# A change to a kernel

A Trainium2 kernel in raw Bass. Each change is traced through the code before it is run; then its result is given, and at the end why.

## The inputs

From the reference program:

~~~python
kernel_name = 'mk_gnn_ffn_d2_gnn_r32_12fd2e'
~~~

The reference program's inputs, by name, type and shape:

~~~text
x: float32 [3125, 256]
src: int32 [50000]
dst: int32 [50000]
L0_gnn_W1: float32 [256, 256]
L0_gnn_b1: float32 [256]
L0_gnn_W2: float32 [256, 256]
L0_gnn_b2: float32 [256]
L0_ffn_W_fx: float32 [256, 512]
L0_ffn_b_fx: float32 [512]
L0_ffn_W_x: float32 [256, 512]
L0_ffn_b_x: float32 [512]
L0_ffn_W_slice: float32 [64, 64]
L0_ffn_b_slice: float32 [64]
L0_ffn_W_q: float32 [64, 64]
L0_ffn_W_k: float32 [64, 64]
L0_ffn_W_v: float32 [64, 64]
L0_ffn_W_out: float32 [512, 256]
L0_ffn_b_out: float32 [256]
L0_ffn_temperature: float32 [1, 8, 1, 1]
L1_gnn_Wq: float32 [256, 256]
L1_gnn_bq: float32 [256]
L1_gnn_Wk: float32 [256, 256]
L1_gnn_bk: float32 [256]
L1_gnn_Wv: float32 [256, 256]
L1_gnn_bv: float32 [256]
L1_gnn_Wp: float32 [256, 256]
L1_gnn_bp: float32 [256]
L1_gnn_ln_g: float32 [256]
L1_gnn_ln_b: float32 [256]
L1_gnn_W1: float32 [1024, 256]
L1_gnn_b1: float32 [1024]
L1_gnn_W2: float32 [256, 1024]
L1_gnn_b2: float32 [256]
L1_ffn_router_w: float32 [32, 256]
L1_ffn_router_b: float32 [32]
L1_ffn_W1: float32 [32, 256, 64]
L1_ffn_b1: float32 [32, 64]
L1_ffn_W2: float32 [32, 64, 256]
L1_ffn_b2: float32 [32, 256]
~~~

## The kernel

This version passes the check below. Parts that the changes do not touch are left out, as marked.

~~~python
from contextlib import ExitStack
import numpy as np
import concourse.bass as bass
from concourse import mybir
F32 = mybir.dt.float32
BF16 = mybir.dt.bfloat16
I32 = mybir.dt.int32
U32 = mybir.dt.uint32
ALU = mybir.AluOpType
ACT = mybir.ActivationFunctionType
AX = mybir.AxisListType.X
P = 128
NODES = 3125
EDGES = 50000
C = 256
KC = C // P
TILES = -(-NODES // P)
ROWS = TILES * P
CHUNKS = -(-EDGES // P)
STEPS = CHUNKS + TILES - 1
STEP_UNROLL = 8
STEPS_RUN = -(-STEPS // STEP_UNROLL) * STEP_UNROLL
STEP_GROUPS = -(-(STEPS_RUN + 1) // P)
STEP_TABLE = STEP_GROUPS * P
ADD_LAG = 6
SPREAD_LAG = 2
PAD_DST = ROWS
U = 4
MEAN_CHUNKS = -(-CHUNKS // U) * U
SUMW = C + 1
H0, D0, G0 = 8, 64, 64
INNER = H0 * D0
H1, D1 = 8, 32
ACCW = C + H1
MLP = 4 * C
MC = MLP // P
EXPERTS, HID = 32, C // 4
EC = EXPERTS * HID // P
# ... lines 39 to 44 stand in the diff
        if begin is not None and v == 0:
            begin(i)
        for lag, body in stages:
            if isinstance(i, int) and not 0 <= i - lag < count:
                continue
            body(i - lag, (v - lag) % unroll)
    head = -(-(depth + unroll) // unroll)
    last = count // unroll
    for i in range(head * unroll):
        turn(i, i % unroll)
    with eng.Fori(head, last) as g:
        for v in range(unroll):
            turn(g * unroll + v, v)
    for i in range(last * unroll, count + depth):
        turn(i, i % unroll)
def landed(t, slot, unroll):
    return (t - slot) * (16 // unroll) + 16
class Chain:
    def __init__(self, eng, sem, start, length):
        self.eng, self.sem, self.start, self.length, self.n = eng, sem, start, length, 0
    def __call__(self, ins):
        ins.then_inc(self.sem, 1)
        self.n += 1
        assert self.n <= self.length
        self.eng.wait_ge(self.sem, self.start + self.n)
def chain(eng, sem, length, at=0):
    return lambda t: Chain(eng, sem, length * t + at, length)
WEIGHTS = ["l0_w1t", "l0_w2t", "l0_fx", "l0_slice_out", "l1_qt", "l1_kvt", "l1_pt", "l1_w1t", "l1_w2t",
           "router_t", "moe_w1", "moe_b1", "moe_w2", "moe_b2", "w_slice", "w_q", "w_k", "w_v", "b_fx_row",
           "l1_b1", "ln_g", "ln_b"]
BIASES = ["b1", "b2", "b_slice", "b_out", "bq", "bkv", "bp", "b2m", "router_b", "temperature"]
def layer_norm(dve, carry_waits, link, row, stats, mean_var, rstd, out, stats_ready, rstd_ready, count, out_ready):
    carry_waits(dve)
    link(dve.bn_stats(stats, row))
    carry_waits(dve)
    dve.bn_aggr(mean_var, stats).then_inc(stats_ready, 1)
    dve.wait_ge(stats_ready, count)
    dve.wait_ge(rstd_ready, count)
    dve.tensor_scalar(out, row, mean_var[:, 0:1], rstd, ALU.subtract, ALU.mult).then_inc(out_ready, 1)
def build(nc, a, out):
    with ExitStack() as ctx:
        def sem(name):
            return ctx.enter_context(nc.semaphore(name))
        def sb(name, shape, dt=F32):
            return ctx.enter_context(nc.sbuf_tensor(name, shape, dt))
        def dram(name, shape):
            return nc.dram_tensor(name, shape, F32, kind="Internal").ap()
        xn_dram = dram("xn_rows", (ROWS, C))
        kv_dram = dram("kv_rows", (ROWS, 2 * C))
        sums_dram = [dram(f"first_end_sums{u}", (ROWS + P, SUMW)) for u in range(U)]
        wt_dram = dram("slice_weights_t", (TILES, P, INNER))
        xn_rows = xn_dram.rearrange("(t p) c -> p t c", p=P)
        kv_rows = kv_dram.rearrange("(t p) c -> p t c", p=P)
        wt_rows = wt_dram.rearrange("t p n -> p t n")
        out_rows = out.rearrange("(t p) c -> p t c", p=P)
        s_fence = sem("fence")
        def carry_waits(eng):
            eng.sem_inc(s_fence, 1)
        def fence(eng, signal, value):
            eng.wait_ge(signal, value)
            carry_waits(eng)
        bank = [ctx.enter_context(nc.psum_tensor(f"bank{i}", [P, 512], F32)) for i in range(8)]
        x = sb("x", [P, TILES, C])
        acc = sb("acc", [P, TILES * ACCW])
        q_tab = sb("q_tab", [P, TILES * C])
        ident = sb("ident", [P, P])
        iota_row = sb("iota_row", [P, P])
        ones = sb("ones", [P, P])
        neg_half = sb("neg_half", [P, 1])
        valid = sb("valid", [P, TILES])
        src_step = sb("src_step", [P, STEP_TABLE])
        dst_step = sb("dst_step", [P, STEP_TABLE])
        acc_off = sb("acc_off", [1, STEP_TABLE + STEP_UNROLL], I32)
        q_off = sb("q_off", [1, STEP_TABLE + STEP_UNROLL], I32)
        w = {name: sb("w_" + name, list(a[name].shape)) for name in WEIGHTS}
        bias = {name: sb("b_" + name, [P, a[name].shape[1]]) for name in BIASES}
        slice_out = sb("slice_out", [P, INNER // P, C])
# ... lines 122 to 131 left out
        def normalize_stages(i):
# ... lines 133 to 136 left out
            def pool_stage(pool):
                def body(t, u):
                    fence(pool, stats_ready, base + t + 1)
                    pool.tensor_scalar(rs, mv[:, 1:2], EPS, None, ALU.add).then_inc(pool_chain, 1)
# ... lines 141 to 155 left out
        with ExitStack() as scope:
            def sc(name, shape, dt=F32):
                return scope.enter_context(nc.sbuf_tensor(name, shape, dt))
# ... lines 159 to 174 left out
            def _(sp):
# ... lines 176 to 179 left out
                for name in BIASES:
                    sp.dma_start(bias[name][:], a[name].broadcast_to((P, a[name].shape[1]))).then_inc(s_w, 16)
# ... lines 182 to 185 left out
            def _(pool):
                link = Chain(pool, s_pchain, 0, 2)
# ... lines 188 to 205 left out
            def _(dve):
                link = Chain(dve, s_dchain, 0, 8 + 3 * JR)
# ... lines 208 to 212 left out
                link(dve.tensor_scalar(tile_end[:], tile_no_i[:], float(P), float(P), ALU.mult, ALU.add))
# ... lines 214 to 221 left out
                link(dve.tensor_tensor(bound[:], bank[0][:, 0:TILES - 1], tile_no[:], ALU.add))
                for j in range(JR):
                    link(dve.tensor_scalar(passed[:], bound[:], step_no[:, j:j + 1], None, ALU.is_lt))
                    link(dve.tensor_reduce(step_tile[:, j:j + 1], passed[:], AX, ALU.add))
# ... lines 226 to 255 left out
        s_xn, s_xt, s_xtc = sem("a_xn_ready"), sem("a_xn_transposed"), sem("a_xnt_copied")
# ... lines 257 to 259 left out
        with ExitStack() as scope:
            def sc(name, shape, dt=F32):
                return scope.enter_context(nc.sbuf_tensor(name, shape, dt))
            xn = sc("a_xn", [P, 2, C])
            xnt = sc("a_xnt", [P, 2, C])
# ... lines 265 to 272 left out
            def _(sp):
                sp.dma_start(w_xt[:], a["w_xt"]).then_inc(s_wx, 16)
                sp.dma_start(b_x[:], a["b_x"]).then_inc(s_wx, 16)
                def store(t, u):
                    sp.wait_ge(s_xn, t + 1)
                    sp.dma_start(xn_rows[:, bass.ds(t, 1), :], xn[:, u:u + 1, :]).then_inc(s_store[u], 16)
                pipeline(sp, TILES, 2, [(0, store)])
# ... lines 280 to 282 left out
            def _(pool):
                pipeline(pool, TILES, 2, [(0, pool_norm(pool))])
            @block.vector
            def _(dve):
                link = Chain(dve, s_fchain, 0, 4)
                link(dve.tensor_scalar(inv_temp[:], bias["temperature"][:], 0.1, 5.0, ALU.max, ALU.min))
# ... lines 289 to 297 left out
                link(dve.tensor_tensor(b_logits[:].rearrange(per_head, h=H0), bank[2][:].rearrange(per_head, h=H0),
                                       bias["b_slice"][:].unsqueeze(1).broadcast_to((P, H0, G0)), ALU.add))
                dve.tensor_tensor(b_logits[:].rearrange(per_head, h=H0), b_logits[:].rearrange(per_head, h=H0),
                                  scale, ALU.mult).then_inc(s_fold, 1)
                dve.tensor_tensor(b1_mlp[:], bank[3][:, 0:MC], w["l1_b1"][:], ALU.add).then_inc(s_fold, 1)
# ... lines 303 to 305 left out
                link(dve.tensor_tensor(bias["b1"][:], bias["b1"][:], bias["b2"][:], ALU.add))
                dve.wait_ge(s_fold, 2 * KC + 2)
                def norm(t, u):
# ... lines 309 to 311 left out
                    link = Chain(dve, s_nchain, t, 1)
                    dve_norm(dve, link, x[:, bass.ds(t, 1), :].rearrange("p a c -> p (a c)"), xn[:, u, :], t, s_xn)
                def add(t, u):
                    dve.wait_ge(s_mm, t + 1)
                    row = x[:, bass.ds(t, 1), :].rearrange("p a c -> p (a c)")
                    link = Chain(dve, s_addchain, t, 1)
                    link(dve.tensor_tensor(row, row, bank[6 + u][:, 0:C], ALU.add))
                    dve.tensor_tensor(row, row, bias["b1"][:], ALU.add).then_inc(s_added, 1)
                pipeline(dve, TILES, 2, [(0, norm), (1, add)])
                dve.wait_ge(s_added, TILES)
            @block.scalar
            def _(act):
                def copy(t, u):
                    act.wait_ge(s_xt, t + 1)
                    if not early(t, 2):
                        act.wait_ge(s_mm, t - 1)
                    act.copy(xnt[:, u, :], bank[4 + u][:, 0:C]).then_inc(s_xtc, 1)
                pipeline(act, TILES, 2, [(0, copy)])
            @block.tensor
            def _(pe):
# ... lines 332 to 343 left out
                def turn_rows(t, u):
                    pe.wait_ge(s_xn, t + 1)
                    if not early(t, 2):
                        pe.wait_ge(s_xtc, t - 1)
                    for k in range(KC):
                        mm = pe.transpose(bank[4 + u][:, k * P:(k + 1) * P], xn[:, u, k * P:(k + 1) * P], ident[:])
                    mm.then_inc(s_xt, 1)
                def product(t, u):
# ... lines 352 to 354 left out
                    for k in range(KC):
                        mm = pe.matmul(bank[6 + u][:, 0:C], xnt[:, u, k * P:(k + 1) * P], w["l0_w1t"][:, k, :],
                                       start=(k == 0), stop=(k == KC - 1))
                    mm.then_inc(s_mm, 1)
                pipeline(pe, TILES, 2, [(0, turn_rows), (1, product)])
# ... lines 360 to 365 left out
        with ExitStack() as scope:
            def sc(name, shape, dt=F32):
                return scope.enter_context(nc.sbuf_tensor(name, shape, dt))
# ... lines 369 to 379 left out
            def _(sp):
# ... lines 381 to 390 left out
                pipeline(sp, MEAN_CHUNKS, U, [(0, load_first)])
            @block.scalar
            def _(act):
                act.wait_ge(s_cols, 32)
                def copy_total(c, u):
# ... lines 396 to 398 left out
                    act.copy(total[:, u, :], bank[u][:, 0:SUMW]).then_inc(s_total, 1)
                def fetch_index(c, u):
                    if not early(c, U):
                        act.wait_ge(s_land[u], landed(c, u, U) - 16)
                    act.copy(index[:, u:u + 1], second_cols[:, bass.ds(c, 1)]).then_inc(s_idx, 1)
                pipeline(act, MEAN_CHUNKS, U, [(0, fetch_index), (2, copy_total)])
            @block.gpsimd
            def _(pool):
# ... lines 407 to 420 left out
                def add(c, u):
# ... lines 422 to 425 left out
                    pool.indirect_dma_start(out=sums_dram[u], in_=total[:, u, :], in_offset=None,
                                            out_offset=bass.IndirectOffsetOnAxis(ap=target[:, u:u + 1], axis=0),
                                            compute_op=ALU.add).then_inc(s_add[u], 16)
                pipeline(pool, MEAN_CHUNKS, U, [(0, gather), (2, add)])
# ... lines 430 to 432 left out
            def _(dve):
# ... lines 434 to 438 left out
                def compare(c, u):
# ... lines 440 to 446 left out
                    link = Chain(dve, s_dup, 4 * c, 4)
# ... lines 448 to 451 left out
                    dve.tensor_tensor(target[:, u:u + 1], dup[:], own, ALU.add).then_inc(s_target, 1)
                pipeline(dve, MEAN_CHUNKS, U, [(0, compare)])
            @block.tensor
            def _(pe):
# ... lines 456 to 462 left out
                pipeline(pe, MEAN_CHUNKS, U, [(1, sum_equal)])
# ... lines 464 to 466 left out
        s_xn, s_xt, s_xtc = sem("b_xn_ready"), sem("b_xn_transposed"), sem("b_xnt_copied")
        s_log, s_shift, s_exp, s_wgt = sem("b_logits_ready"), sem("b_shifted"), sem("b_exp_ready"), sem("b_weights_ready")
        s_wsum, s_u, s_wt, s_wtc = sem("b_weights_summed"), sem("b_sliced"), sem("b_weights_transposed"), sem("b_wt_copied")
        s_c0, s_c1, s_c2, s_c3 = sem("b_mean_chain"), sem("b_norm_chain"), sem("b_shift_chain"), sem("b_weigh_chain")
# ... lines 471 to 474 left out
        with ExitStack() as scope:
            def sc(name, shape, dt=F32):
                return scope.enter_context(nc.sbuf_tensor(name, shape, dt))
            mean, meant = sc("b_mean", [P, 2, C]), sc("b_meant", [P, 2, C])
            xn, xnt = sc("b_xn", [P, 2, C]), sc("b_xnt", [P, 2, C])
# ... lines 480 to 487 left out
            def _(sp):
# ... lines 489 to 497 left out
                pipeline(sp, TILES, 2, [(0, load), (4, store)])
# ... lines 499 to 501 left out
            def _(pool):
                pool.memset(wsum[:], 0.0).then_inc(s_init, 1)
                pool.wait_ge(s_init, 1)
                def sum_weights(t, u):
# ... lines 506 to 508 left out
                    pool.tensor_tensor(wsum[:], wsum[:], soft_flat[:, u, :], ALU.add).then_inc(s_wsum, 1)
                pipeline(pool, TILES, 2, [(3, sum_weights), (1, pool_norm(pool))])
                pool.wait_ge(s_wsum, TILES)
            @block.vector
            def _(dve):
                def node_mean(t, u):
# ... lines 515 to 517 left out
                    link = Chain(dve, s_c0, 3 * t, 3)
                    link(dve.tensor_reduce(sums_of[:], sums[:, u, :, :].rearrange("p k w -> p w k"), AX, ALU.add))
# ... lines 520 to 523 left out
                def add_and_norm(t, u):
# ... lines 525 to 527 left out
                    link = Chain(dve, s_c1, 2 * t, 2)
                    row = x[:, bass.ds(t, 1), :].rearrange("p a c -> p (a c)")
                    link(dve.tensor_tensor(row, row, bank[1][:, 0:C], ALU.add))
                    dve_norm(dve, link, row, xn[:, u, :], t, s_xn)
                def shift(t, u):
# ... lines 533 to 536 left out
                    link = Chain(dve, s_c2, 2 * t, 2)
                    link(dve.tensor_tensor(soft_flat[:, u, :], bank[3][:], b_logits[:], ALU.add))
# ... lines 539 to 541 left out
                def weigh(t, u):
                    dve.wait_ge(s_exp, t + 1)
                    link = Chain(dve, s_c3, 3 * t, 3)
                    link(dve.tensor_reduce(hsum[:], soft[:, u, :, :], AX, ALU.add))
# ... lines 546 to 549 left out
                pipeline(dve, TILES, 2, [(3, weigh), (2, shift), (1, add_and_norm), (0, node_mean)])
            @block.scalar
            def _(act):
                def copy_wt(t, u):
# ... lines 554 to 556 left out
                    act.copy(wt[:, u, :], bank[7][:]).then_inc(s_wtc, 1)
# ... lines 558 to 560 left out
                def copy_xnt(t, u):
# ... lines 562 to 564 left out
                    act.copy(xnt[:, u, :], bank[2][:, 0:C]).then_inc(s_xtc, 1)
                def copy_meant(t, u):
# ... lines 567 to 569 left out
                    act.copy(meant[:, u, :], bank[0][:, 0:C]).then_inc(s_meantc, 1)
                pipeline(act, TILES, 2, [(3, copy_wt), (2, exponent), (1, copy_xnt), (0, copy_meant)])
            @block.tensor
            def _(pe):
                def slices(t, u):
                    pe.wait_ge(s_wgt, t + 1)
                    for m in range(INNER // P):
                        mm = pe.matmul(bank[5 + m // 2][:, (m % 2) * C:(m % 2 + 1) * C], soft_flat[:, u, m * P:(m + 1) * P],
                                       xn[:, u, :], start=(early(t, 1) and m % 2 == 0), stop=False, skip_group_check=True)
# ... lines 579 to 584 left out
                def logits(t, u):
# ... lines 586 to 588 left out
                    for k in range(KC):
                        mm = pe.matmul(bank[3][:], xnt[:, u, k * P:(k + 1) * P], w_logits[:, k, :],
                                       start=(k == 0), stop=(k == KC - 1))
                    mm.then_inc(s_log, 1)
                def project_mean(t, u):
                    pe.wait_ge(s_meantc, t + 1)
                    if not early(t, 1):
                        pe.wait_ge(s_xn, t)
# ... lines 597 to 600 left out
                def turn_xn(t, u):
                    pe.wait_ge(s_xn, t + 1)
                    if not early(t, 1):
                        pe.wait_ge(s_xtc, t)
                    for k in range(KC):
                        mm = pe.transpose(bank[2][:, k * P:(k + 1) * P], xn[:, u, k * P:(k + 1) * P], ident[:])
# ... lines 607 to 614 left out
                pipeline(pe, TILES, 2, [(3, slices), (2, logits), (1, project_mean), (1, turn_xn), (0, turn_mean)])
        s_cv, s_cp, s_ca = sem("c_vector_steps"), sem("c_tensor_steps"), sem("c_exp_ready")
        s_pack = sem("c_slice_out_packed")
        with ExitStack() as scope:
            def sc(name, shape, dt=F32):
                return scope.enter_context(nc.sbuf_tensor(name, shape, dt))
# ... lines 621 to 632 left out
            attended = acc[0:G0, H0 * C:2 * H0 * C].rearrange("p (h c) -> p h c", h=H0)
# ... lines 634 to 645 left out
            def _(dve):
                count = [0]
                def link(ins):
                    ins.then_inc(s_cv, 1)
                    count[0] += 1
                    dve.wait_ge(s_cv, count[0])
                dve.wait_ge(s_cp, T_NORM)
                link(dve.tensor_copy(norm[:], bank[0][:, 0:MI]))
                link(dve.tensor_scalar(share[:], norm[:], 1e-5, None, ALU.add))
# ... lines 655 to 675 left out
                link(dve.tensor_reduce(ssum[:], prob[:], AX, ALU.add))
# ... lines 677 to 683 left out
                for i in range(H0 // 2):
                    dve.wait_ge(s_cp, T_VOUT + 1 + i)
                    link(dve.tensor_copy(attended[:, 2 * i:2 * i + 2, :],
                                         bank[(5, 6, 7, 0)[i]][0:G0, :].rearrange("p (h c) -> p h c", h=2)))
                assert count[0] == C_LAST
# ... lines 689 to 735 left out
            def _(sp):
                sp.wait_ge(s_cv, C_LAST)
                pairs = attended.rearrange("p (m two) c -> p two m c", two=2)
# ... lines 739 to 742 left out
        s_o, s_xn, s_xt, s_xtc = sem("d_slices_ready"), sem("d_xn_ready"), sem("d_xn_transposed"), sem("d_xnt_copied")
        s_qkv, s_q, s_kv = sem("d_products_ready"), sem("d_queries_kept"), sem("d_kv_ready")
        s_c1, s_zero = sem("d_norm_chain"), sem("d_acc_zeroed")
        s_load = [sem(f"d_wt_landed{u}") for u in range(2)]
        s_store = [sem(f"d_kv_stored{u}") for u in range(2)]
        with ExitStack() as scope:
            def sc(name, shape, dt=F32):
                return scope.enter_context(nc.sbuf_tensor(name, shape, dt))
            wt = sc("d_wt", [P, 2, INNER])
            xn, xnt = sc("d_xn", [P, 2, C]), sc("d_xnt", [P, 2, C])
# ... lines 753 to 755 left out
            def _(sp):
# ... lines 757 to 760 left out
                pipeline(sp, TILES, 2, [(0, load)])
            @block.gpsimd
            def _(pool):
                pool.memset(acc[:], 0.0).then_inc(s_zero, 1)
                pipeline(pool, TILES, 2, [(0, pool_norm(pool))])
                pool.wait_ge(s_zero, 1)
            @block.vector
            def _(dve):
                def keep(t, u):
                    dve.wait_ge(s_qkv, t + 1)
                    dve.tensor_tensor(q_tab[:, bass.ds(t * C, C)], bank[4 + u][:, 0:C], bias["bq"][:], ALU.add
# ... lines 772 to 774 left out
                    dve.tensor_tensor(kv[:, u, :], bank[6 + u][:], bias["bkv"][:], ALU.add).then_inc(s_kv, 1)
                def add_and_norm(t, u):
# ... lines 777 to 779 left out
                    link = Chain(dve, s_c1, 3 * t, 3)
                    row = x[:, bass.ds(t, 1), :].rearrange("p a c -> p (a c)")
                    link(dve.tensor_tensor(row, row, bank[u][:, 0:C], ALU.add))
                    link(dve.tensor_tensor(row, row, bias["b_out"][:], ALU.add))
                    dve_norm(dve, link, row, xn[:, u, :], t, s_xn)
                pipeline(dve, TILES, 2, [(1, keep), (0, add_and_norm)])
                dve.wait_ge(s_q, TILES)
            @block.scalar
            def _(act):
                def copy_xnt(t, u):
# ... lines 790 to 792 left out
                    act.copy(xnt[:, u, :], bank[2 + u][:, 0:C]).then_inc(s_xtc, 1)
# ... lines 794 to 796 left out
                pipeline(act, TILES, 2, [(1, store), (0, copy_xnt)])
# ... lines 798 to 800 left out
            def _(pe):
                def project(t, u):
# ... lines 803 to 805 left out
                    for k in range(KC):
                        pe.matmul(bank[4 + u][:, 0:C], xnt[:, u, k * P:(k + 1) * P], w["l1_qt"][:, k, :],
                                  start=(k == 0), stop=(k == KC - 1))
                    for k in range(KC):
                        mm = pe.matmul(bank[6 + u][:], xnt[:, u, k * P:(k + 1) * P], w["l1_kvt"][:, k, :],
                                       start=(k == 0), stop=(k == KC - 1))
                    mm.then_inc(s_qkv, 1)
                def spread_slices(t, u):
                    pe.wait_ge(s_load[u], landed(t, u, 2))
                    if not early(t, 2):
                        pe.wait_ge(s_xn, t - 1)
# ... lines 817 to 820 left out
                def turn_xn(t, u):
                    pe.wait_ge(s_xn, t + 1)
                    if not early(t, 2):
                        pe.wait_ge(s_xtc, t - 1)
                    for k in range(KC):
                        mm = pe.transpose(bank[2 + u][:, k * P:(k + 1) * P], xn[:, u, k * P:(k + 1) * P], ident[:])
                    mm.then_inc(s_xt, 1)
                pipeline(pe, TILES, 2, [(1, project), (0, spread_slices), (0, turn_xn)])
# ... lines 829 to 833 left out
        with ExitStack() as scope:
            def sc(name, shape, dt=F32):
                return scope.enter_context(nc.sbuf_tensor(name, shape, dt))
# ... lines 837 to 847 left out
            def _(pool):
# ... lines 849 to 855 left out
                pipeline(pool, STEPS_RUN, E, [(0, gather)])
            @block.scalar
            def _(act):
# ... lines 859 to 863 left out
                def copy_onehot_t(s, u):
# ... lines 865 to 867 left out
                    act.copy(onehot_t[:, u % M, :], bank[u % 2][:, 0:P]).then_inc(s_ohc, 1)
                def fetch_index(s, u):
                    if not early(s, E):
                        fence(act, s_land[u], landed(s, u, E) - 16)
                    act.copy(index[:, u:u + 1], src_step[:, bass.ds(s, 1)]).then_inc(s_idx, 1)
                pipeline(act, STEPS_RUN, E, [(0, fetch_index), (3, exponent), (1, copy_onehot_t)])
            @block.vector
            def _(dve):
                heads = "p (h d) -> p h d"
                offsets = []
                def load_offsets(i):
                    offsets[:] = nc.values_load_multi_w_load_instructions(
                        acc_off[0:1, bass.ds(i, E)], engines=(mybir.EngineType.DVE,), min_val=0,
                        max_val=(TILES - 1) * ACCW)[1]
                def make_onehot(s, u):
                    if not early(s, E):
                        dve.wait_ge(s_sum, s - (E - 1))
                    dve.tensor_scalar(onehot[:, u, :], iota_row[:], dst_step[:, bass.ds(s, 1)], None,
                                      ALU.is_equal).then_inc(s_oh, 1)
                def product(s, u):
                    dve.wait_ge(s_qe, s + 1)
                    dve.wait_ge(s_land[u], landed(s, u, E))
                    dve.scalar_tensor_tensor(out=prod[:, u % 2, :], in0=bank[2 + u % 2][:, 0:C], scalar=float(D1) ** -0.5,
                                             in1=kv[:, u, 0:C], op0=ALU.mult, op1=ALU.mult).then_inc(s_prod, 1)
                def scores(s, u):
                    dve.wait_ge(s_prod, s + 1)
                    dve.tensor_reduce(score[:, u % M, :], prod[:, u % 2, :].rearrange(heads, h=H1), AX, ALU.add
                                      ).then_inc(s_c, 1)
                def clip(s, u):
                    dve.wait_ge(s_c, s + 1)
                    dve.tensor_scalar(score[:, u % M, :], score[:, u % M, :], 10.0, -10.0, ALU.min, ALU.max
                                      ).then_inc(s_clip, 1)
                def message(s, u):
                    dve.wait_ge(s_exp, s + 1)
                    dve.tensor_tensor(msg[:, u % M, 0:C].rearrange(heads, h=H1), kv[:, u, C:2 * C].rearrange(heads, h=H1),
                                      msg[:, u % M, C:ACCW].unsqueeze(2).broadcast_to((P, H1, D1)), ALU.mult
                                      ).then_inc(s_msg, 1)
                def accumulate(s, u):
                    dve.wait_ge(s_sum, s + 1)
                    if not early(s, 1):
                        dve.wait_ge(s_acc, s)
                    row = acc[:, bass.ds(offsets[(u + ADD_LAG) % E], ACCW)]
                    dve.tensor_tensor(row, row, bank[4 + u % 2][:, 0:ACCW], ALU.add).then_inc(s_acc, 1)
                pipeline(dve, STEPS_RUN, E, [(3, product), (4, message), (3, scores), (0, make_onehot), (3, clip),
                                             (ADD_LAG, accumulate)], load_offsets)
                dve.wait_ge(s_acc, STEPS_RUN)
            @block.tensor
            def _(pe):
                offsets = []
                def load_offsets(i):
                    offsets[:] = nc.values_load_multi_w_load_instructions(
                        q_off[0:1, bass.ds(i, E)], engines=(mybir.EngineType.PE,), min_val=0, max_val=(TILES - 1) * C)[1]
                def turn_onehot(s, u):
                    pe.wait_ge(s_oh, s + 1)
                    if not early(s, 2):
                        pe.wait_ge(s_ohc, s - 1)
                    pe.transpose(bank[u % 2][:, 0:P], onehot[:, u, :], ident[:]).then_inc(s_oht, 1)
                def spread_queries(s, u):
                    pe.wait_ge(s_ohc, s + 1)
                    if not early(s, 2):
                        pe.wait_ge(s_prod, s - 1)
                    pe.matmul(bank[2 + u % 2][:, 0:C], onehot_t[:, u % M, :],
                              q_tab[:, bass.ds(offsets[(u + SPREAD_LAG) % E], C)], start=True, stop=True
                              ).then_inc(s_qe, 1)
                def sum_messages(s, u):
                    pe.wait_ge(s_msg, s + 1)
                    if not early(s, 2):
                        pe.wait_ge(s_acc, s - 1)
                    pe.matmul(bank[4 + u % 2][:, 0:ACCW], onehot[:, u, :], msg[:, u % M, :], start=True, stop=True
                              ).then_inc(s_sum, 1)
                pipeline(pe, STEPS_RUN, E, [(5, sum_messages), (SPREAD_LAG, spread_queries), (1, turn_onehot)],
                         load_offsets)
        pool_norm1, dve_norm1 = normalize_stages(0)
        pool_norm2, dve_norm2 = normalize_stages(1)
        pool_norm3, dve_norm3 = normalize_stages(2)
        s_wv, s_wvt, s_wvtc, s_y = sem("f_attended_ready"), sem("f_attended_transposed"), sem("f_attended_t_copied"), sem("f_y_ready")
        s_feat, s_hn, s_hnt, s_hntc = sem("f_features_ready"), sem("f_hn_ready"), sem("f_hn_transposed"), sem("f_hnt_copied")
        s_hid, s_gelu, s_down = sem("f_hidden_ready"), sem("f_gelu_ready"), sem("f_down_ready")
        s_xn, s_xnt, s_xntc = sem("g_xn_ready"), sem("g_xn_transposed"), sem("g_xnt_copied")
        s_route, s_pick, s_pickt, s_picktc = sem("g_router_ready"), sem("g_pick_ready"), sem("g_pick_transposed"), sem("g_pick_t_copied")
        s_eh, s_relu, s_eo = sem("g_expert_hidden_ready"), sem("g_relu_ready"), sem("g_expert_out_ready")
        s_done, s_pre = sem("g_rows_done"), sem("g_constants_ready")
        s_c0, s_c1, s_c3, s_c4, s_c6 = sem("f_attended_chain"), sem("f_y_chain"), sem("f_down_chain"), sem("g_route_chain"), sem("g_out_chain")
        s_n0, s_n1, s_n3 = sem("f_feature_norm_chain"), sem("f_hn_chain"), sem("g_xn_chain")
        s_store = [sem(f"g_rows_stored{u}") for u in range(2)]
        with ExitStack() as scope:
# ... lines 954 to 960 stand in the diff
            e_hidden = units[:, 2 * MC:2 * (MC + EC), :].rearrange("p (u m) n -> p u m n", u=2)
            xn, xnt = sc("g_xn", [P, 2, C]), sc("g_xnt", [P, 2, C])
            logit, is_max, rank, best = (sc("g_" + n, [P, k]) for n, k in (("logit", EXPERTS), ("is_max", EXPERTS),
                                                                          ("rank", EXPERTS), ("best", 1)))
            pick = sc("g_pick", [P, 2, EXPERTS])
            pick_t, pick_tb = sc("g_pick_t", [EXPERTS, 2, P]), sc("g_pick_tb", [EXPERTS, 2, P], BF16)
            res = sc("g_res", [P, 2, C])
            block = scope.enter_context(nc.Block())
            QC = 4
            EQ = EC // QC
            @block.sync
            def _(sp):
                def store(t, u):
                    sp.wait_ge(s_done, t + 1)
                    sp.dma_start(out_rows[:, bass.ds(t, 1), :], res[:, u:u + 1, :]).then_inc(s_store[u], 16)
                pipeline(sp, TILES, 2, [(0, store)])
                for u in range(2):
# ... lines 978 to 984 stand in the diff
                def row_of(t):
                    return x[:, bass.ds(t, 1), :].rearrange("p a c -> p (a c)")
                def attended(t, u):
                    if not early(t, 2):
                        dve.wait_ge(s_wvt, t - 1)
                    link = Chain(dve, s_c0, 2 * t, 2)
                    link(dve.tensor_scalar(inv_den[:], acc[:, bass.ds(t * ACCW + C, H1)], 1e-30, None, ALU.max))
                    link(dve.reciprocal(inv_den[:], inv_den[:]))
                    dve.tensor_tensor(wv[:, u, :].rearrange(heads, h=H1),
                                      acc[:, bass.ds(t * ACCW, C)].rearrange(heads, h=H1),
                                      inv_den[:].unsqueeze(2).broadcast_to((P, H1, D1)), ALU.mult).then_inc(s_wv, 1)
                    dve_norm1(dve, Chain(dve, s_n0, t, 1), row_of(t), feat[:, u, :], t, s_feat)
# ... lines 997 to 1013 stand in the diff
                    dve_norm3(dve, Chain(dve, s_n3, t, 1), row_of(t), xn[:, u, :], t, s_xn)
                def route(t, u):
                    dve.wait_ge(s_route, t + 1)
                    if not early(t, 2):
                        dve.wait_ge(s_pickt, t - 1)
                    link = Chain(dve, s_c4, 5 * t, 5)
                    link(dve.tensor_tensor(logit[:], bank[1][:, C:C + EXPERTS], bias["router_b"][:], ALU.add))
                    link(dve.tensor_reduce(best[:], logit[:], AX, ALU.max))
                    link(dve.tensor_scalar(is_max[:], logit[:], best[:], None, ALU.is_equal))
                    link(dve.tensor_tensor(rank[:], is_max[:], countdown[:], ALU.mult))
                    link(dve.tensor_reduce(best[:], rank[:], AX, ALU.max))
                    dve.tensor_scalar(pick[:, u, :], countdown[:], best[:], None, ALU.is_equal).then_inc(s_pick, 1)
                def finish(t, u):
                    dve.wait_ge(s_eo, t + 1)
                    if not early(t, 2):
                        dve.wait_ge(s_store[u], landed(t, u, 2) - 16)
                    dve.scalar_tensor_tensor(out=res[:, u, :], in0=bank[3][:, 0:C], scalar=0.0, in1=row_of(t),
                                             op0=ALU.max, op1=ALU.add).then_inc(s_done, 1)
# ... lines 1032 to 1038 stand in the diff
                def relu(t, u):
                    for q in range(EQ):
                        act.wait_ge(s_eh, t * EQ + q + 1)
                        if q == 0 and not early(t, 2):
                            act.wait_ge(s_eo, t - 1)
                        for i in range(QC):
                            m = q * QC + i
                            ins = act.activation(e_hidden[:, u, m, :], bank[6 + q % 2][:, i * P:(i + 1) * P], ACT.Relu,
                                                 bias=w["moe_b1"][:, m:m + 1])
                        ins.then_inc(s_relu, 1)
                def copy_pick_t(t, u):
                    act.wait_ge(s_pickt, t + 1)
                    if not early(t, 2):
                        act.wait_ge(s_eo, t - 1)
                    act.copy(pick_t[:, u, :], bank[1][0:EXPERTS, C + P:C + 2 * P]).then_inc(s_picktc, 1)
                    act.copy(pick_tb[:, u, :], bank[1][0:EXPERTS, C + P:C + 2 * P]).then_inc(s_picktc, 1)
                def copy_xnt(t, u):
# ... lines 1056 to 1062 stand in the diff
                        act.wait_ge(s_down, t - 1)
                    for m in range(MC):
                        ins = act.activation(hidden[:, u, m, :], bank[4 + m // 4][:, (m % 4) * P:(m % 4 + 1) * P], ACT.Gelu,
                                             bias=b1_mlp[:, m:m + 1])
                    ins.then_inc(s_gelu, 1)
                def copy_hnt(t, u):
                    act.wait_ge(s_hnt, t + 1)
                    if not early(t, 2):
                        act.wait_ge(s_hid, t - 1)
                    act.copy(hnt[:, u, :], bank[0][:, 0:C]).then_inc(s_hntc, 1)
                def copy_wvt(t, u):
                    act.wait_ge(s_wvt, t + 1)
# ... lines 1075 to 1081 stand in the diff
                    for k in range(KC):
# ... lines 1083 to 1091 stand in the diff
                        pe.matmul(bank[3][:, 0:C], e_hidden[:, u, m, :], w["moe_w2"][:, m, :], start=(m == 0), stop=False)
                    pe.matmul(bank[3][:, 0:C], pick_t[:, u, :], w["moe_b2"][:], start=False, stop=True).then_inc(s_eo, 1)
                def experts_hidden(t, u):
                    pe.wait_ge(s_picktc, 2 * t + 2)
                    for m in range(EC):
                        q = m // QC
                        if m % QC == 0 and not early(t * EQ + q, 2):
                            pe.wait_ge(s_relu, t * EQ + q - 1)
                        cols, target = slice(m * P, (m + 1) * P), bank[6 + q % 2][:, (m % QC) * P:(m % QC + 1) * P]
                        for k in range(KC):
                            pe.matmul(target, w["moe_w1"][:, k, cols], xnt[:, u, k * P:(k + 1) * P], start=(k == 0), stop=False)
                        mm = pe.matmul(target, moe_mask[:, cols], pick_tb[:, u, :], start=False, stop=True)
                        if m % QC == QC - 1:
# ... lines 1105 to 1110 stand in the diff
                    mm.then_inc(s_route, 1)
                def turn_pick(t, u):
                    pe.wait_ge(s_pick, t + 1)
# ... lines 1114 to 1132 stand in the diff
                        pe.wait_ge(s_gelu, t)
                    for m in range(MC):
                        for k in range(KC):
                            mm = pe.matmul(bank[4 + m // 4][:, (m % 4) * P:(m % 4 + 1) * P],
                                           w["l1_w1t"][:, k, m * P:(m + 1) * P], hnt[:, u, k * P:(k + 1) * P],
# ... lines 1138 to 1160 stand in the diff
    import concourse.bacc as bacc
    from concourse.bass_utils import run_bass_kernel_spmd
    g = {k: np.asarray(v) for k, v in inputs.items()}
    def by_channel(m):
        return m.reshape(-1, P, m.shape[1]).transpose(1, 0, 2)
    pad = STEP_TABLE * P - EDGES
    src = np.pad(g["src"].astype(np.int32), (0, pad)).reshape(STEP_TABLE, P)
    dst = np.pad(g["dst"].astype(np.int32), (0, pad), constant_values=PAD_DST).reshape(STEP_TABLE, P)
    pad = MEAN_CHUNKS * P - EDGES
    first = np.pad(g["src"].astype(np.int32), (0, pad), constant_values=ROWS).reshape(MEAN_CHUNKS, P)
    second = np.pad(g["dst"].astype(np.int32), (0, pad)).reshape(MEAN_CHUNKS, P)
    moe_w1 = g["L1_ffn_W1"].transpose(1, 0, 2).reshape(C, EXPERTS * HID)
    mask = np.where(np.arange(EXPERTS * HID)[None] // HID == np.arange(EXPERTS)[:, None], 0.0, -1e30)
    arrays = {
        "x": np.pad(g["x"], ((0, ROWS - NODES), (0, 0))),
        "edge_rows": np.concatenate([src, dst], axis=1),
        "first_rows": first, "first_cols": first.T, "second_cols": second.T,
        "l0_w1t": by_channel(g["L0_gnn_W1"].T), "l0_w2t": by_channel(g["L0_gnn_W2"].T),
        "l0_fx": by_channel(g["L0_ffn_W_fx"]),
        "w_xt": g["L0_ffn_W_x"].T.reshape(H0, D0, C).transpose(1, 0, 2),
        "b_x": g["L0_ffn_b_x"].reshape(H0, D0).T,
        "w_slice": g["L0_ffn_W_slice"], "w_q": g["L0_ffn_W_q"], "w_k": g["L0_ffn_W_k"], "w_v": g["L0_ffn_W_v"],
        "b_fx_row": g["L0_ffn_b_fx"][None],
        "l0_slice_out": g["L0_ffn_W_out"].reshape(H0, D0, C).transpose(1, 0, 2),
        "l1_qt": by_channel(g["L1_gnn_Wq"].T),
        "l1_kvt": by_channel(np.concatenate([g["L1_gnn_Wk"].T, g["L1_gnn_Wv"].T], axis=1)),
        "l1_pt": by_channel(g["L1_gnn_Wp"].T),
        "l1_w1t": by_channel(g["L1_gnn_W1"].T), "l1_w2t": by_channel(g["L1_gnn_W2"].T),
        "l1_b1": g["L1_gnn_b1"].reshape(MC, P).T,
        "ln_g": g["L1_gnn_ln_g"].reshape(KC, P).T, "ln_b": g["L1_gnn_ln_b"].reshape(KC, P).T,
        "router_t": by_channel(g["L1_ffn_router_w"].T),
        "moe_w1": by_channel(moe_w1), "moe_b1": g["L1_ffn_b1"].reshape(EC, P).T,
        "moe_w2": by_channel(g["L1_ffn_W2"].reshape(EXPERTS * HID, C)), "moe_b2": g["L1_ffn_b2"],
        "moe_mask": mask.astype(ml_dtypes.bfloat16),
        "b1": g["L0_gnn_b1"][None], "b2": g["L0_gnn_b2"][None], "b_slice": g["L0_ffn_b_slice"][None],
        "b_out": g["L0_ffn_b_out"][None], "bq": g["L1_gnn_bq"][None],
        "bkv": np.concatenate([g["L1_gnn_bk"], g["L1_gnn_bv"]])[None],
        "bp": g["L1_gnn_bp"][None], "b2m": g["L1_gnn_b2"][None], "router_b": g["L1_ffn_router_b"][None],
        "temperature": g["L0_ffn_temperature"].reshape(1, H0),
    }
    arrays = {k: np.ascontiguousarray(v) for k, v in arrays.items()}
    nc = bacc.Bacc("TRN2", target_bir_lowering=False, num_devices=1)
    aps = {k: nc.dram_tensor("in_" + k, v.shape, mybir.dt.from_np(v.dtype), kind="ExternalInput").ap()
           for k, v in arrays.items()}
    out = nc.dram_tensor("out_rows", OUT_SHAPE, F32, kind="ExternalOutput").ap()
    build(nc, aps, out)
    r = run_bass_kernel_spmd(nc, [{"in_" + k: v for k, v in arrays.items()}], core_ids=[0])
    return r.results[0]["out_rows"][:NODES]
~~~

## The check

Each version is built for the chip and then run in the instruction-level simulator with its race detector on. The run must end, and the outputs must be finite and agree with the reference within bounds. A version can fail by a data race, a semaphore race, a deadlock, NaN or inf, wrong values, a read of memory that it has not written, or a refusal by the build. The simulator fills memory that was never written with NaN and refuses most reads of bytes that still belong to an earlier tile.

## Change 1, to the kernel above

~~~diff
--- before.py
+++ after.py
@@ -39,6 +39,8 @@
 EPS = 1e-5
 def early(t, n):
     return isinstance(t, int) and t < n
+def late(t, count, n):
+    return isinstance(t, int) and t >= count - n
 def pipeline(eng, count, unroll, stages, begin=None):
     depth = max(lag for lag, _ in stages)
     def turn(i, v):
@@ -954,7 +956,8 @@
             def sc(name, shape, dt=F32):
                 return scope.enter_context(nc.sbuf_tensor(name, shape, dt))
             inv_den = sc("f_inv_den", [P, H1])
-            wv, wvt, feat, y = (sc("f_" + n, [P, 2, C]) for n in ("wv", "wvt", "feat", "y"))
+            wv, wvt, feat = (sc("f_" + n, [P, 2, C]) for n in ("wv", "wvt", "feat"))
+            y = sc("f_y", [P, C])
             hn, hnt = sc("f_hn", [P, 2, C]), sc("f_hnt", [P, 2, C])
             units = q_tab[:].rearrange("p (m n) -> p m n", n=P)
             hidden = units[:, 0:2 * MC, :].rearrange("p (u m) n -> p u m n", u=2)
@@ -978,7 +981,7 @@
                     sp.wait_ge(s_store[u], 16 * len(range(u, TILES, 2)))
             @block.gpsimd
             def _(pool):
-                pipeline(pool, TILES, 2, [(3, pool_norm3(pool)), (1, pool_norm2(pool)), (0, pool_norm1(pool))])
+                pipeline(pool, TILES, 2, [(5, pool_norm3(pool)), (2, pool_norm2(pool)), (0, pool_norm1(pool))])
             @block.vector
             def _(dve):
                 heads = "p (h d) -> p h d"
@@ -997,17 +1000,17 @@
                 def y_and_norm(t, u):
                     dve.wait_ge(s_y, t + 1)
                     dve.wait_ge(s_feat, t + 1)
-                    link = Chain(dve, s_c1, 2 * t, 2)
-                    link(dve.tensor_tensor(y[:, u, :], bank[2][:, 0:C], feat[:, u, :], ALU.add))
-                    link(dve.tensor_tensor(y[:, u, :], y[:, u, :], bias["bp"][:], ALU.add))
+                    link = Chain(dve, s_c1, 3 * t, 3)
+                    link(dve.tensor_tensor(y[:], bank[2][:, 0:C], feat[:, u, :], ALU.add))
+                    link(dve.tensor_tensor(y[:], y[:], bias["bp"][:], ALU.add))
+                    link(dve.tensor_tensor(row_of(t), row_of(t), y[:], ALU.add))
                     if not early(t, 2):
                         dve.wait_ge(s_hnt, t - 1)
-                    dve_norm2(dve, Chain(dve, s_n1, t, 1), y[:, u, :], hn[:, u, :], t, s_hn)
+                    dve_norm2(dve, Chain(dve, s_n1, t, 1), y[:], hn[:, u, :], t, s_hn)
                 def down_and_norm(t, u):
                     dve.wait_ge(s_down, t + 1)
-                    link = Chain(dve, s_c3, 3 * t, 3)
+                    link = Chain(dve, s_c3, 2 * t, 2)
                     link(dve.tensor_tensor(row_of(t), row_of(t), bank[3][:, 0:C], ALU.add))
-                    link(dve.tensor_tensor(row_of(t), row_of(t), y[:, u, :], ALU.add))
                     link(dve.tensor_tensor(row_of(t), row_of(t), bias["b2m"][:], ALU.add))
                     if not early(t, 2):
                         dve.wait_ge(s_xnt, t - 1)
@@ -1032,7 +1035,7 @@
                 dve.tensor_scalar(countdown[:], iota_row[:, 0:EXPERTS], -1.0, float(EXPERTS), ALU.mult, ALU.add
                                   ).then_inc(s_pre, 1)
                 dve.wait_ge(s_pre, 1)
-                pipeline(dve, TILES, 2, [(6, finish), (4, route), (3, down_and_norm), (1, y_and_norm), (0, attended)])
+                pipeline(dve, TILES, 2, [(9, finish), (7, route), (5, down_and_norm), (2, y_and_norm), (0, attended)])
                 dve.wait_ge(s_done, TILES)
             @block.scalar
             def _(act):
@@ -1056,7 +1059,7 @@
                     act.wait_ge(s_xnt, t + 1)
                     if not early(t, 2):
                         act.wait_ge(s_eh, (t - 1) * EQ)
-                    act.copy(xnt[:, u, :], bank[1][:, 0:C]).then_inc(s_xntc, 1)
+                    act.copy(xnt[:, u, :], bank[0][:, 0:C]).then_inc(s_xntc, 1)
                 def gelu(t, u):
                     act.wait_ge(s_hid, t + 1)
                     if not early(t, 2):
@@ -1075,7 +1078,7 @@
                     if not early(t, 2):
                         act.wait_ge(s_y, t - 1)
                     act.copy(wvt[:, u, :], bank[2][:, 0:C]).then_inc(s_wvtc, 1)
-                pipeline(act, TILES, 2, [(5, relu), (4, copy_pick_t), (3, copy_xnt), (2, gelu), (1, copy_hnt), (0, copy_wvt)])
+                pipeline(act, TILES, 2, [(8, copy_pick_t), (8, relu), (1, copy_wvt), (6, copy_xnt), (4, gelu), (3, copy_hnt)])
             @block.tensor
             def _(pe):
                 def turn(t, rows, target, done):
@@ -1083,9 +1086,9 @@
                         mm = pe.transpose(target[:, k * P:(k + 1) * P], rows[:, k * P:(k + 1) * P], ident[:])
                     mm.then_inc(done, 1)
                 def experts_out(t, u):
-                    if not early(t, 1):
+                    pe.wait_ge(s_xn, TILES if late(t, TILES, 4) else t + 4)
+                    if late(t, TILES, 3):
                         pe.wait_ge(s_done, t)
-                    pe.wait_ge(s_xn, min(t + 3, TILES) if isinstance(t, int) else t + 3)
                     for m in range(EC):
                         if m % QC == 0:
                             pe.wait_ge(s_relu, t * EQ + m // QC + 1)
@@ -1105,6 +1108,8 @@
                             mm.then_inc(s_eh, 1)
                 def router(t, u):
                     pe.wait_ge(s_xntc, t + 1)
+                    if not early(t, 1):
+                        pe.wait_ge(s_picktc, 2 * t)
                     for k in range(KC):
                         mm = pe.matmul(bank[1][:, C:C + EXPERTS], xnt[:, u, k * P:(k + 1) * P], w["router_t"][:, k, :],
                                        start=(k == 0), stop=(k == KC - 1))
@@ -1114,19 +1119,20 @@
                     pe.transpose(bank[1][0:EXPERTS, C + P:C + 2 * P], pick[:, u, :], ident[:]).then_inc(s_pickt, 1)
                 def down(t, u):
                     pe.wait_ge(s_gelu, t + 1)
-                    if not early(t, 1):
+                    if not early(t, 4):
+                        pe.wait_ge(s_done, t - 3)
+                    elif not early(t, 1):
                         pe.wait_ge(s_xn, t)
-                    if not early(t, 3):
-                        pe.wait_ge(s_done, t - 2)
                     for m in range(MC):
                         mm = pe.matmul(bank[3][:, 0:C], hidden[:, u, m, :], w["l1_w2t"][:, m, :],
                                        start=(m == 0), stop=(m == MC - 1))
                     mm.then_inc(s_down, 1)
                 def turn_xn(t, u):
                     pe.wait_ge(s_xn, t + 1)
-                    if not early(t, 1):
-                        pe.wait_ge(s_picktc, 2 * t)
-                    turn(t, xn[:, u, :], bank[1][:, 0:C], s_xnt)
+                    pe.wait_ge(s_hntc, TILES if late(t, TILES, 3) else t + 3)
+                    if late(t, TILES, 2):
+                        pe.wait_ge(s_xntc, t)
+                    turn(t, xn[:, u, :], bank[0][:, 0:C], s_xnt)
                 def up(t, u):
                     pe.wait_ge(s_hntc, t + 1)
                     if not early(t, 1):
@@ -1138,23 +1144,29 @@
                                            start=(k == 0), stop=(k == KC - 1))
                     mm.then_inc(s_hid, 1)
                 def attention_out(t, u):
-                    pe.wait_ge(s_wvtc, t + 1)
+                    pe.wait_ge(s_wvtc, TILES if late(t, TILES, 2) else t + 2)
+                    if late(t, TILES, 1):
+                        pe.wait_ge(s_hn, t)
                     for k in range(KC):
                         mm = pe.matmul(bank[2][:, 0:C], wvt[:, u, k * P:(k + 1) * P], w["l1_pt"][:, k, :],
                                        start=(k == 0), stop=(k == KC - 1))
                     mm.then_inc(s_y, 1)
                 def turn_hn(t, u):
                     pe.wait_ge(s_hn, t + 1)
-                    if not early(t, 1):
+                    if not early(t, 3):
+                        pe.wait_ge(s_xntc, t - 2)
+                    elif not early(t, 1):
                         pe.wait_ge(s_hntc, t)
                     turn(t, hn[:, u, :], bank[0][:, 0:C], s_hnt)
                 def turn_wv(t, u):
                     pe.wait_ge(s_wv, t + 1)
-                    if not early(t, 1):
-                        pe.wait_ge(s_hn, t)
+                    if not early(t, 2):
+                        pe.wait_ge(s_hn, t - 1)
+                    elif t == 1:
+                        pe.wait_ge(s_wvtc, 1)
                     turn(t, wv[:, u, :], bank[2][:, 0:C], s_wvt)
-                pipeline(pe, TILES, 2, [(6, experts_out), (5, experts_hidden), (4, router), (4, turn_pick), (3, down), (3, turn_xn),
-                                        (2, up), (1, attention_out), (1, turn_hn), (0, turn_wv)])
+                pipeline(pe, TILES, 2, [(6, turn_xn), (8, turn_pick), (9, experts_out), (8, experts_hidden),
+                                        (7, router), (1, turn_wv), (5, down), (4, up), (3, turn_hn), (2, attention_out)])
 OUT_SHAPE = (ROWS, C)
 def kernel(**inputs):
     import ml_dtypes
~~~

### Trace

1. Hunks in diff order.
 - `late` is added.
 - `y` drops from `[P, 2, C]` to `[P, C]`.
 - Pool lags go from 3/1/0 to 5/2/0.
 - `y_and_norm` gets a 3-link chain on `s_c1` and adds `y` into the x row. `down_and_norm` gets a 2-link chain on `s_c3`.
 - DVE lags become finish 9, route 7, down 5, y 2, attended 0.
 - `copy_xnt` reads bank 0. ACT order becomes pick 8, relu 8, wvt 1, xnt 6, gelu 4, hnt 3.
 - PE waits change in `experts_out` and `down` (bank 3), `router` (bank 1), `turn_xn` and `turn_hn` (bank 0), `attention_out` and `turn_wv` (bank 2). The PE stage list is reordered.

2. Loop bounds. TILES = 25 and unroll is 2. On PE the depth is 9, so head = 6: static turns 0..11, Fori turns 12..23, static turns 24..33. Could a register t need a `late` branch, which a register never takes? The highest register t is 23 minus the lag: experts_out 14, turn_xn 17, attention_out 21. The earliest late values are 21, 22 and 23, so none is missed. Register t is also at least 12-9 = 3. The `early` thresholds need t >= 4 for down (register t starts at 7) and t >= 3 for turn_hn (starts at 9). Both hold.

3. Bank 0. PE turn i runs turn_xn(i-6), later turn_hn(i-3).
 - turn_xn(t) at turn t+6 follows turn_hn(t+2) from turn t+5. `s_hntc >= t+3` means copy_hnt(t+2) has read it. The older copy_xnt(t-1) was awaited by turn_hn(t+2) with `s_xntc, t-2`, that is value t.
 - turn_hn(t) follows turn_xn(t-3) of the same turn and waits for `s_xntc` t-2, which is copy_xnt(t-3).
 - First trips: turn_hn(1) and turn_hn(2) wait for hntc 1 and 2. turn_hn(3) waits for xntc 1.
 - Last trips: turn_xn(22) waits for hntc 25. turn_xn(23) and turn_xn(24) wait for xntc 23 and 24.
 Every read of bank 0 precedes the next write.

4. Bank 2. Turn i runs turn_wv(i-1), then attention_out(i-2).
 - turn_wv(t) overwrites attention_out(t-2), whose reader is the first link of y_and_norm(t-2). `s_hn >= t-1` comes after that read.
 - attention_out(t) overwrites turn_wv(t+1), and `s_wvtc >= t+2` closes that. The read of attention_out(t-1) was awaited by turn_wv(t+1).
 - First trips: turn_wv(1) waits for wvtc 1, attention_out(0) for wvtc 2, turn_wv(2) for hn 1.
 - Last trips: attention_out(23) waits for 25, and turn_wv(24) had waited for hn 23. attention_out(24) adds `s_hn` 24.
 Clean at both ends.

5. Bank 3. Turn i runs experts_out(i-9), then down(i-5).
 - experts_out(t) follows down(t+3), and `s_xn >= t+4` covers the DVE read. finish(t-1) was awaited by down(t+3) as `s_done` t.
 - down(t) follows experts_out(t-4) and waits for `s_done` t-3.
 - First trips: down(1..3) wait for xn 1..3. experts_out(0) waits for xn 4. down(4) waits for done 1.
 - Last trips: experts_out(21) waits for xn 25 after down(24) waited for done 21. 22, 23 and 24 wait for done 22, 23 and 24.
 The accumulation groups never interleave, so `start` clears nothing live. The Trainium skill makes an access by two engines at once to the same bank and quadrant an error even on disjoint columns. Here the semaphores separate them.

6. Bank 1. Router writes columns 256..287 and turn_pick writes 384..511. turn_pick(t) at turn t+8 follows router(t), and `s_pick >= t+1` comes after route's read. router(t) at turn t+7 follows turn_pick(t-1) in the same turn, and the moved `s_picktc, 2 * t` needs both ACT copies of t-1. route(t) then reads after router(t), so ACT is already out of the bank.

7. Does the single `y` get overwritten while norm2 still reads it? y_and_norm(t+1) waits for `s_y >= t+2`. attention_out(t+1) comes after turn_wv(t+2), which waits for `s_hn >= t+1`; for t+1 = 24 attention_out itself waits for hn 24. So norm2(t), whose last instruction increments `s_hn`, has finished.

8. x row. The new add on row_of(t) must follow norm1(t)'s final read. `dve.wait_ge(s_feat, t + 1)` stands before it, and each write is linked. The sum x + y + down + b2m is the old one in a different rounding order. Norm2 normalizes `y[:]`, not the row, as before. down_and_norm keeps two adds and 2t/2; y_and_norm has three and 3t/3. The Chain asserts hold and no count has a gap.

9. `feat` still has two slots while the lag is now 2. In DVE turn i, y_and_norm(i-2) is listed before attended(i), and its link waits out the read of feat before norm1(i) rewrites the slot. The other slots:
 - wv: `s_wvt` t-1.
 - wvt: `s_y` t-1.
 - hn: `s_hnt` t-1.
 - hnt: `s_hid` t-1.
 - xn: `s_xnt` t-1.
 - xnt: `s_eh` (t-1)*4 covers experts_hidden(t-2), and router(t-2) ran a turn before that.
 - pick_t and pick_tb: `s_eo` t-1, with experts_hidden(t-2) a turn before experts_out(t-2).
 - hidden: `s_down` t-1; e_hidden: `s_eo` t-1.

10. Norm scratch. Attended(t+1) now starts without the earlier wait on `s_feat` t+1, while norm1(t)'s last op reads `mv` and `rs`. On DVE, bn_stats(t+1) is linked before bn_aggr rewrites mv, and DVE is strict FIFO. Pool rewrites rs only after `stats_ready` of t+1, which follows that link. The bodies in lines 133-136 and 141-155 are left out, so how the detector counts this is not fully visible. Norm2 is covered by step 7. Norm3(t) is awaited by turn_xn(t) before down(t+1).

11. Deadlock, for one turn i.
 - PE turn_xn(i-6), turn_pick(i-8) and experts_out(i-9) need only turn i-1 work of DVE and ACT.
 - experts_hidden(i-8) needs copy_pick_t(i-8), first in ACT's turn and fed by turn_pick already issued. It then trades groups with relu(i-8), whose `s_eo` i-9 was met by PE turn i-1.
 - router(i-7) needs the same pick copies and copy_xnt(i-7) from ACT turn i-1.
 - turn_wv(i-1) needs attended(i-1) and y_and_norm(i-3), both DVE turn i-1.
 - down(i-5) needs `s_done` i-8, which is finish(i-9), first in DVE's turn and fed by experts_out.
 - up(i-4) needs ACT turn i-1.
 - turn_hn(i-3) needs copy_xnt(i-6), which sits after copy_wvt(i-1); both have their PE sources issued.
 - attention_out needs copy_wvt(i-1), also issuable.
 - DVE route(i-7), down_and_norm(i-5) and y_and_norm(i-2) each wait on PE stages whose own waits were just met. Pool's norm order 3, 2, 1 matches DVE's.
 No cycle appears. In the tail, experts_out(24) at turn 33 needs finish(23) of DVE turn 32.

12. Operands. `copy_xnt` and `turn_xn` both name `bank[0][:, 0:C]`, and each ACT, DVE or PE operand stays legal. `y[:]` is SBUF with 128 partitions and memory shrinks. No removed name is still printed.

13. Weighing. No fault was found on any bank, slot, chain or wait cycle. The riskiest new access is the single `y` rewritten by y_and_norm(t+1), closed by `pe.wait_ge(s_hn, t - 1)` in turn_wv ahead of attention_out. The residual doubt is norm1's scratch in the unprinted lines. The forecast is that this version should pass.

Verdict before the run: it passes the check (chance of passing: 88 in 100).

### Result

The version passed the check.

## Why change 1 passed

A near version failed with a data race:

~~~text
PsumBankConflict: PSUM bank conflict (core 0): PE WRITE(bank0) and the earlier Activation READ(bank0) both use PSUM bank 0, partitions 0-31, and nothing orders them: the earlier instruction is Activation instruction #2851 and engine PE is only synchronized with Activation instructions through #2842.
Prior Instruction I-6551 : ACT TensorCopy wait:S[g_expert_hidden_ready]>=84 out=[dt.float32@g_xnt_set:[[512, 128], [1, 256]]] in=[dt.float32@bank0_set:[[512, 128], [1, 256]]]  update:S[g_xnt_copied]++1
[cut]
~~~

From that version to this one:

~~~diff
--- before.py
+++ after.py
@@ -40,4 +40,6 @@
 def early(t, n):
     return isinstance(t, int) and t < n
+def late(t, count, n):
+    return isinstance(t, int) and t >= count - n
 def pipeline(eng, count, unroll, stages, begin=None):
     depth = max(lag for lag, _ in stages)
@@ -1085,5 +1087,7 @@
                     mm.then_inc(done, 1)
                 def experts_out(t, u):
-                    pe.wait_ge(s_xn, min(t + 4, TILES) if isinstance(t, int) else t + 4)
+                    pe.wait_ge(s_xn, TILES if late(t, TILES, 4) else t + 4)
+                    if late(t, TILES, 3):
+                        pe.wait_ge(s_done, t)
                     for m in range(EC):
                         if m % QC == 0:
@@ -1126,5 +1130,7 @@
                 def turn_xn(t, u):
                     pe.wait_ge(s_xn, t + 1)
-                    pe.wait_ge(s_hntc, min(t + 3, TILES) if isinstance(t, int) else t + 3)
+                    pe.wait_ge(s_hntc, TILES if late(t, TILES, 3) else t + 3)
+                    if late(t, TILES, 2):
+                        pe.wait_ge(s_xntc, t)
                     turn(t, xn[:, u, :], bank[0][:, 0:C], s_xnt)
                 def up(t, u):
@@ -1139,5 +1145,7 @@
                     mm.then_inc(s_hid, 1)
                 def attention_out(t, u):
-                    pe.wait_ge(s_wvtc, min(t + 2, TILES) if isinstance(t, int) else t + 2)
+                    pe.wait_ge(s_wvtc, TILES if late(t, TILES, 2) else t + 2)
+                    if late(t, TILES, 1):
+                        pe.wait_ge(s_hn, t)
                     for k in range(KC):
                         mm = pe.matmul(bank[2][:, 0:C], wvt[:, u, k * P:(k + 1) * P], w["l1_pt"][:, k, :],
~~~

Bank 0 could break most easily. It carries `turn_hn` at lag 3 and `turn_xn` at lag 6, and ACT reads them at the same lags and in the same order. In steady state `turn_xn(t)` follows `turn_hn(t+2)`. `s_hntc` t+3 clears the newest reader, and the wait inside `turn_hn(t+2)`, `pe.wait_ge(s_xntc, t - 2)`, clears `copy_xnt(t-1)`.

At the tail this stops: the last `turn_hn` is tile 24, in turn 27, and it waits only for `s_xntc` 22. `turn_xn(22)` runs in turn 28 and `turn_xn(23)` in turn 29, with no `turn_hn` between. The near version's capped wait asks for 25 both times. `copy_hnt(24)` satisfies it in ACT turn 27, before `copy_xnt(22)` in ACT turn 28.

The message fits. The prior read waits for `g_expert_hidden_ready` >=84, and (t-1)*EQ = 84 with EQ = 4 gives t = 22. The PE write is therefore likely `turn_xn(23)`, as the message does not name it.

`if late(t, TILES, 2): pe.wait_ge(s_xntc, t)` asks for 23 at tile 23 and 24 at tile 24, which orders both reads. The deciding rule comes from the message and the PSUM page: two engines on one bank and quadrant need an order. The page makes two engines there at the same time a hardware error on a chip; the chip was not run.

The trace in hindsight. The forecast was right. Step 3 decided it: "turn_xn(23) and turn_xn(24) wait for xntc 23 and 24", the wait whose absence the near version's message shows. Step 2 bounds the register trips correctly, so no tail tile is missed. Step 10 rested partly on left-out normalization lines; the pass settles for the checker that the norm1 scratch is ordered. Step 9's slot list leaves out `pick` and `res`, whose printed waits `s_pickt` t-1 and `landed(t, u, 2) - 16` cover them. The trace skips the single `inv_den`, which the linked `bn_stats` after its last reader keeps ordered. Step 11's finding of no cycle is confirmed by the run ending.

To carry over. When stages sharing a PSUM bank are moved to different pipeline lags, check the drain turns: once the partner stage has run out, a wait capped at TILES stops advancing, and each remaining write whose previous tile's reader no earlier wait covers needs its own wait that covers that reader.
